# A change to a kernel

A Trainium2 kernel in raw Bass. Each change is traced through the code before it is run; then its result is given, and at the end why.

## The inputs

The reference program's inputs, by name, type and shape:

~~~text
x: float32 [64, 256, 256]
adj: float32 [256, 256]
L0_gnn_W1: float32 [256, 512]
L0_gnn_W2: float32 [512, 1024]
L0_gnn_W3: float32 [1024, 256]
L1_gnn_W1: float32 [256, 128]
L1_gnn_b1: float32 [128]
L1_gnn_W2: float32 [128, 256]
L1_gnn_b2: float32 [256]
~~~

## The kernel

This version passes the check below. Parts that the changes do not touch are left out, as marked.

~~~python
import collections
from collections import namedtuple
from contextlib import ExitStack
import concourse.bass as bass
from concourse import mybir
F32 = mybir.dt.float32
ALU = mybir.AluOpType
ACT = mybir.ActivationFunctionType
AX = mybir.AxisListType
P = 128
N = 256
NB = N // P
# ... lines 13 to 28 left out
def gnn_spectral_kernel(nc, x, adj, g_w1, g_w2, g_w3, s_w1, s_b1, s_w2, s_b2, out):
    B = x.shape[0]
    F = x.shape[2]
# ... lines 32 to 39 left out
    with ExitStack() as ctx:
# ... lines 41 to 140 left out
        hid = sb("hid", [P, 2, NB, H1])
# ... lines 142 to 144 left out
        res = sb("res", [P, 2, NB, F])
# ... lines 146 to 184 left out
        unit, evac, x1_ready, x1_saved = sem("unit"), sem("evac"), sem("x1_ready"), sem("x1_saved")
# ... lines 186 to 194 left out
        w1sum = sb("w1sum", [P, 4, N])
        primer = sb("primer", [P, len(FROM_ONE)])
        block = ctx.enter_context(nc.Block())
        def blocks(k0):
            return range(1 if k0 + 1 >= P else 0, NB)
        def columns(k0):
            return max(k0, P) if k0 + 1 >= P else k0 + 1
        GROUPS = [(n, n + 1, 11, 0.54) for n in range(11)]
        GROUPS += [(11, 12, 12, 0.54), (12, 13, 12, 0.54), (13, 21, 12, 0.54), (21, 22, 13, 0.54)]
        WITH_STEPS = GROUPS[-1][1]
        FIRST_STEP = [sum((b - a) * n for a, b, n, _ in GROUPS[:g]) for g in range(len(GROUPS))]
# ... lines 206 to 214 stand in the diff
            units = [("hid", j, q) for j in range(2) for q in range(NB)]
# ... lines 216 to 229 stand in the diff
        FULL, LATE, ENDING = plan(), late_plan(1), late_plan(0)
        PERIOD, LATE_PERIOD = len(FULL.units), len(LATE.units)
        LATE_P = LATE.at["P1", 0, 0]
        LATE_HID = [(j, q) for j in range(2) for q in range(NB)]
        BANK_OF = {"H1": 1, "H5": 3, "H2": 0, "H6": 1, "H7": 1, "H3": 3, "H4": 1, "agg": 1}
        BANK_OF.update({p + n: 0 if n in "1674" else 1 for p in "PG" for n in "1567324"})
        def late_bank(unit):
            stage, j, q = unit
            if stage in ("agg2", "res"):
                return {"agg2": (2, 1, 0, 3), "res": (2, 0)}[stage][2 * q + j]
            return BANK_OF[stage] + 2 * j
        def bank_of(plan_, i):
            return ring[i % 4 if plan_ is FULL else late_bank(plan_.units[i])]
        def emptied(plan_, i):
            units = LATE.units + plan_.units
# ... lines 245 to 251 stand in the diff
            return LATE_PERIOD * pair + (PERIOD - LATE_PERIOD) * FIRST_LATE + 2 + len(LATE_HID)
# ... lines 253 to 259 stand in the diff
        def beside(steps, share, parts):
            filled = [([], []) for _ in range(steps)]
            total, done = sum(size for _, _, size in parts), 0
            for i, m, size in parts:
                step, place = divmod(done * steps / total, 1)
                filled[int(step)][int(place >= share)].append((i, m))
                done += size
            return filled
        def w1_block(f, c):
            return w1[:, f, N * c:N * c + N]
        def node_block(n):
            return h[:, (n - 1) // 2, (n - 1) % 2, :]
        def hid_block(name):
            j, c = {"C11": (0, 0), "C12": (0, 1), "C21": (1, 0), "C22": (1, 1)}[name]
            return hid[:, j, :, N * c:N * c + N]
# ... lines 275 to 286 left out
        def left_sum(n, half):
            return (hid[:, n - 1, half, :].rearrange("p (d n) -> p d n", d=2) if n < 3 else
# ... lines 289 to 295 left out
        def g3_kept(p):
            return {"G1": h2T[:, 0, 0, :].rearrange("p (m n) -> p m n", m=NB), "G6": proj[:, 0, :, :],
                    "G5": backT[:, 0, :].rearrange("p (m n) -> p m n", m=NB),
                    "G2": g3_block(0, 0), "G7": g3_block(1, 1), "G3": g3_block(0, 1), "G4": g3_block(1, 0)}[p]
# ... lines 300 to 310 left out
        ONTO = {"P6": "P1", "P3": "P5", "P7": "P6", "P4": "P7"}
        FINS = ADDS
        LEFTS = [(n, half) for n in (1, 2, 3, 4) for half in range(2)]
        HID_ADDS = (("C11", "H1", "H2"), ("C22", "H5", "H7"), ("C12", "H6", "H3"))
        G3_ADDS = (("G2", "G1"), ("G7", "G5"), ("G3", "G6"))
        POOL_ORDER = [("turn", n) for n in range(1, 5)] + [("add", n) for n in range(len(ADDS))]
        POOL_ORDER += [("left", n) for n in range(len(LEFTS))] + [("g3", n) for n in range(len(G3_ADDS))]
        LATE_ORDER = [("add", n) for n in range(len(ADDS))] + [("left", n) for n in range(len(LEFTS))]
        LATE_ORDER += [("nodes", n) for n in range(1, 5)] + [("g3", n) for n in range(len(G3_ADDS))]
        LATE_ORDER += [("hid", n) for n in range(len(HID_ADDS))]
        def needs(kind, n):
            at = FULL.at
            if kind == "unit":
                stage, j, q = FULL.units[n]
                out = [("evac", n - 4)] if n >= 4 else []
                out += [("evac", 2 * j + 1)] if stage == "agg2" else []
                if q == 0 and j == 0:
# ... lines 328 to 334 stand in the diff
                return [("add", n)]
            if kind == "turn":
                return [("evac", at["agg2", 1, min(n - 1, 1)])]
            if kind == "add":
                return [("evac", at[LAST_OF[ADDS[n][0]], ADDS[n][1], 0])]
# ... lines 340 to 346 stand in the diff
            first, last, size = {}, {}, collections.Counter()
            for s, slot in enumerate(filled):
                for place in range(2):
                    for i, m in slot[place]:
                        first.setdefault(i, s)
                        last[i] = s
            for i, _, part in WORK:
                size[i] += part
            total = sum(size.values())
            lines = {"pe": [("unit", i) for i in range(PERIOD)], "pool": list(POOL_ORDER),
                     "evac": [("evac", i) for i in range(PERIOD)], "fin": [("fin", n) for n in range(len(FINS))]}
            free = dict.fromkeys(("pe", "pool", "act"), 0.0)
            began, ended, slots = {}, {}, {}
            while any(lines.values()):
                ready = []
                for line, events in lines.items():
                    if events and all(x in ended for x in needs(*events[0])):
                        engine = "act" if line in ("evac", "fin") else line
                        start = max([free[engine]] + [ended[x] + 0.1 for x in needs(*events[0])])
                        ready.append((start, line != "fin", line, engine))
# ... lines 367 to 373 stand in the diff
                if kind == "unit":
                    assert all(x <= first[n] for x in behind), (event, steps)
                    slots[event] = last[n]
                elif kind == "evac":
                    slots[event] = last[n]
                else:
                    wanted = int((start + 0.4) // tau) if kind == "fin" else int(max(start - 3.2, 0) // tau)
                    slots[event] = max(behind + [min(wanted, steps - 1)])
            by_slot = [[] for _ in range(steps)]
            pool_turns = [[] for _ in range(steps)]
            latest = 0
            for event in sorted(began, key=began.get):
# ... lines 386 to 390 left out
            early = [[e[1:] for e in es if e[0] <= s * tau + 2.2] for s, es in enumerate(by_slot)]
            late = [[e[1:] for e in es if e[0] > s * tau + 2.2] for s, es in enumerate(by_slot)]
# ... lines 393 to 395 left out
        HID_AFTER = {LATE.at["res", 0, 0]: 0, LATE.at["res", 1, 0]: 1, LATE.at["H4", 0, 0]: 2}
        ACT_ORDER = []
        for i in range(LATE_PERIOD):
            ACT_ORDER += [("evac", i)] + [("ln",) + x for x in LN_AFTER.get(i - LATE_P, [])]
            ACT_ORDER += [("fin", n) for n in FINS_AFTER.get(i - LATE_P, [])] + [("hidfin", HID_AFTER[n]) for n in (i,) if n in HID_AFTER]
        SUMS_ORDER = [("turn", n) for n in range(1, 5)] + [(kind, j) for kind in ("mean", "scale") for j in range(2)]
        SUMS_ORDER += LATE_ORDER + [("x", j) for j in range(2)]
        def late_needs(event, bridge):
            kind, n, at = event[0], event[1], LATE.at
            if kind == "unit":
                stage, j, q = LATE.units[n] if n >= 0 else ("first", 0, 0)
                if n < 0:
                    return []
                out = [("evac", emptied(LATE, n))] if emptied(LATE, n) >= 0 else []
                if stage == "agg2" and bridge:
                    out += [("evac", 2 * j - 3)]
                if stage == "agg":
                    out += [("ln", 2, j)]
                if stage in ("H5", "H6", "H7", "H3"):
                    out += [("nodes", {"H5": 1, "H6": 2, "H7": 3, "H3": 4}[stage])]
                if q == 0 and j == 0:
# ... lines 417 to 423 stand in the diff
                return [("add" if kind == "fin" else "hid", n)]
            if kind == "ln":
                return [[], [("mean", event[2])], [("scale", event[2])]][n]
            if kind in ("mean", "scale"):
                return [("ln", int(kind == "scale"), n)]
            if kind == "turn":
                return [("evac", at["agg2", 1, 0])]
            if kind == "nodes":
                return [("evac", at["agg", 1, 0])]
            if kind == "hid":
                return [("evac", at[HID_ADDS[n][2], 0, 0])]
            if kind == "x":
                return [("evac", at["res", n, 0])]
            if kind == "add":
                return [("evac", at[LAST_OF[ADDS[n][0]], ADDS[n][1], 0])]
# ... lines 439 to 445 stand in the diff
            first, last, size = {}, {}, collections.Counter()
            for s, slot in enumerate(beside(steps, share, parts)):
                for i, m in slot[0] + slot[1]:
                    first.setdefault(i, s)
                    last[i] = s
            for i, _, part in parts:
                size[i] += part
            total = sum(size.values())
            lines = {"pe": [("unit", i) for i in sorted(size)], "pool": list(SUMS_ORDER),
                     "act": [("evac", i) for i in sorted(size) if i < 0] + ACT_ORDER}
            TOOK = {"ln": 0.8, "mean": 0.15, "scale": 0.5, "fin": 0.65, "hidfin": 0.65, "g3": 0.75, "nodes": 0.75}
            free = dict.fromkeys(lines, 0.0)
            began, ended, slots = {}, {}, {}
            while any(lines.values()):
                ready = []
                for engine, events in lines.items():
                    if events and all(x in ended for x in late_needs(events[0], bridge)):
                        ready.append((max([free[engine]] + [ended[x] + 0.1 for x in late_needs(events[0], bridge)]), engine))
                start, engine = min(ready)
                event = lines[engine].pop(0)
# ... lines 466 to 472 stand in the diff
                if kind == "unit":
                    assert all(x <= first[n] for x in behind), (event, steps)
                    slots[event] = last[n]
                else:
                    wanted = int((start if engine == "act" else max(start - 3.2, 0)) // tau)
                    slots[event] = max(behind + [min(wanted, steps - 1)])
            early, late, sums = ([[] for _ in range(steps)] for _ in range(3))
            latest = (0, 0)
            for event in [("evac", i) for i in sorted(size) if i < 0] + ACT_ORDER:
                s = slots[event]
                latest = max(latest, (s, int(began[event] > s * tau + 2.2)))
# ... lines 484 to 491 left out
        for (first, last, steps, _), k0 in zip(GROUPS, FIRST_STEP):
            assert last - first == 1 or steps % 2 == 0 and k0 + 1 >= P
        @block.sync
        def _(sp):
            sp.dma_start(adj_sb[:, :, :], adj.rearrange("(b p) n -> p b n", p=P)).then_inc(load_adj, 16)
            def load(dst, sems, pair):
                for j in range(2):
                    sp.dma_start(dst[:, j, :, :], xrows[bass.ds(2 * pair + j, 1), :, :, :]
                                 .rearrange("o p b f -> p (o b) f")).then_inc(sems[j], 16)
            def save_pair(pair):
                sp.wait_ge(x1_ready, 2 * pair + 3)
                for j in range(2):
                    sp.dma_start(x1rows[bass.ds(2 * pair + j, 1), :, :, :].rearrange("o p b f -> p (o b) f"),
                                 xres[:, j, :, :]).then_inc(x1_saved, 16)
                sp.wait_ge(x1_saved, 32 * pair + 32)
            load(xl, load_xl, 0)
            for dst, src, landed in ((w1, g_w1, load_w1), (w2, g_w2, load_w), (w3, g_w3, load_w), (v1, s_w1, load_w)):
                sp.dma_start(dst[:, :, :], src.rearrange("(b p) n -> p b n", p=P)).then_inc(landed, 16)
            sp.dma_start(v2[:, :], s_w2).then_inc(load_w, 16)
            sp.dma_start(c1[:, :], s_b1.rearrange("(p o) -> p o", o=1)).then_inc(load_w, 16)
            sp.dma_start(c2[:, :], s_b2.rearrange("(o n) -> o n", o=1).to_broadcast([P, F])).then_inc(load_w, 16)
            load(xres, load_xr, 0)
            sp.wait_ge(h_ready, 2)
            load(xl, load_xl, 1)
            with sp.Fori(0, PAIRS - 2) as t:
                sp.wait_ge(h_ready, 2 * t + 4)
                load(xl, load_xl, t + 2)
                save_pair(t)
                load(xres, load_xr, t + 1)
            def load_one(b, slot):
                sp.dma_start(xin[:, slot, :, :], x1rows[bass.ds(b, 1), :, :, :]
                             .rearrange("o p b f -> p (o b) f")).then_inc(load_x1[slot], 16)
            def store_one(b, slot):
                sp.wait_ge(fin_ready, b + 2)
                sp.dma_start(outrows[bass.ds(b, 1), :, :, :].rearrange("o p b f -> p (o b) f"),
                             xin[:, slot, :, :]).then_inc(stored, 16)
                sp.wait_ge(stored, 16 * b + 16)
            for b in range(SLOTS2 // 2):
                load_one(b, b)
            save_pair(PAIRS - 2)
            load(xres, load_xr, PAIRS - 1)
            sp.wait_ge(unit, before(PAIRS - 1, ENDING) + ENDING.at["G1", 0, 0])
            for b in range(SLOTS2 // 2, SLOTS2):
                load_one(b, b)
            save_pair(PAIRS - 1)
            with sp.Fori(0, B // SLOTS2 - 1) as t:
                for s in range(SLOTS2):
                    store_one(SLOTS2 * t + s, s)
                    load_one(SLOTS2 * (t + 1) + s, s)
            for s in range(SLOTS2):
                store_one(B - SLOTS2 + s, s)
        @block.gpsimd
        def _(pool):
            pool.memset(ones[:, :], 1.0).then_inc(consts, 1)
            pool.memset(below[:, :, :], 1.0).then_inc(consts, 1)
            pool.memset(ident[:, :, :], 0.0).then_inc(consts, 1)
# ... lines 548 to 550 left out
            for i, value in enumerate((-1.0 / F, 1.0 / F, LN_EPS, -1.0)):
                pool.memset(coef[:, i, :], value).then_inc(consts, 1)
            for i, first in enumerate(FROM_ONE):
                pool.memset(primer[:, i:i + 1], 0.0).then_inc(first, 2 if first is evac else 1)
# ... lines 555 to 570 left out
            def ln_minus_mean(pair, j):
                st = stat[:, j, :, :]
                n = 2 * pair + j
                pool.wait_ge(ln_sum, n + 1)
                pool.tensor_tensor(st[:, 1, :], st[:, 0, :], coef[:, 0, :], ALU.mult).then_inc(ln_mean, 1)
            def ln_scale(pair, j):
                st = stat[:, j, :, :]
                n = 2 * pair + j
                pool.wait_ge(ln_sq, n + 1)
                pool.tensor_tensor(st[:, 3, :], st[:, 2, :], coef[:, 1, :], ALU.mult).then_inc(ln_p, 1)
                pool.wait_ge(ln_p, 4 * n + 1)
                pool.tensor_tensor(st[:, 3, :], st[:, 3, :], coef[:, 2, :], ALU.add).then_inc(ln_p, 1)
                pool.wait_ge(ln_p, 4 * n + 2)
                pool.tensor_tensor(st[:, 4, :], st[:, 3, :], mhalf[:, :], ALU.pow).then_inc(ln_p, 1)
                pool.wait_ge(ln_p, 4 * n + 3)
                pool.tensor_tensor(st[:, 5, :], st[:, 1, :], st[:, 4, :], ALU.mult).then_inc(ln_p, 1)
            def add_x(pair, j, plan_=FULL):
                pool.wait_ge(load_xr[j], 16 * pair + 16)
                pool.wait_ge(evac, before(pair, plan_) + plan_.at["res", j, 0] + 3)
                pool.tensor_tensor(xres[:, j, :, :], xres[:, j, :, :], res[:, j, :, :], ALU.add).then_inc(x1_ready, 1)
# ... lines 591 to 609 left out
            def sum_of_nodes(pair, n):
# ... lines 611 to 613 left out
                if n == 1:
                    pool.wait_ge(evac, before(pair - 1, LATE) + LATE.at["agg", 1, 0] + 3)
# ... lines 616 to 618 left out
            def add_hid(pair, n):
                name, other, block_ = HID_ADDS[n]
                pool.wait_ge(evac, before(pair - 1, LATE) + LATE.at[block_, 0, 0] + 3)
                pool.tensor_tensor(hid_block(name), hid_kept(other), hid_block(name), ALU.add).then_inc(hid_added, 1)
            def sum_of_moving(pair, n, plan_=FULL):
                a, b = {1: (agg2T[:, 1, 0:2, :], agg2T[:, 0, 0:2, :]), 2: (agg2T[:, 1, 2:4, :], moving_sum(1)),
                        3: (agg2T[:, 1, 2:4, :], agg2T[:, 1, 0:2, :]), 4: (agg2T[:, 0, 2:4, :], moving_sum(2))}[n]
                pool.wait_ge(evac, before(pair, plan_) + plan_.at["agg2", 1, 1 if n > 1 and plan_ is FULL else 0] + 3)
# ... lines 627 to 629 left out
            def add_products(pair, n, plan_=FULL):
                name, half = ADDS[n]
                block_ = hid2_block(name, half)
                other = kept({"C12": "P6", "C22": "P5", "C11": "P1"}[name], half)
                pool.wait_ge(evac, before(pair, plan_) + plan_.at[LAST_OF[name], half, 0] + 3)
                pool.tensor_tensor(block_, other, block_, ALU.add).then_inc(added, 1)
            def sum_of_left(pair, n, plan_=FULL):
# ... lines 637 to 641 left out
                elif part == 2:
                    pool.wait_ge(fin, len(FINS) * pair + 5 + half)
                    pool.wait_ge(left_ready, len(LEFTS) * pair + 1 + half)
                    ins = pool.tensor_tensor(left_sum(2, half), left_sum(1, half), c11, ALU.subtract)
                elif part == 3:
                    pool.wait_ge(fin, len(FINS) * pair + 5 + half)
                    ins = pool.tensor_tensor(left_sum(3, half), c11, c12, ALU.subtract)
                else:
                    pool.wait_ge(evac, before(pair, plan_) + plan_.at["P4", half, 0] + 3)
                    pool.wait_ge(left_ready, len(LEFTS) * pair + 3 + half)
                    ins = pool.tensor_tensor(left_sum(4, half), c21, left_sum(2, half), ALU.subtract)
# ... lines 653 to 659 stand in the diff
                    sum_of_moving(pair, n, plan_)
                elif kind == "add":
                    add_products(pair, n, plan_)
                elif kind == "left":
                    sum_of_left(pair, n, plan_)
                elif kind == "hid":
                    add_hid(pair + 1, n)
                elif kind == "nodes":
                    sum_of_nodes(pair + 1, n)
                elif kind == "mean":
                    ln_minus_mean(pair + 1, n)
                elif kind == "scale":
                    ln_scale(pair + 1, n)
                elif kind == "x":
# ... lines 674 to 680 left out
            def pool_steps(t, first_step, k0, steps, pool_turns, plan_):
                for s in range(steps):
                    keep_reflector(first_step + s, blocks(k0 + s)[0])
                    if plan_ is FULL and s in LN_AT:
                        ln_minus_mean(t + 1, LN_AT.index(s))
                    if plan_ is FULL and s - 2 in LN_AT:
# ... lines 687 to 701 left out
                if plan_ is FULL:
# ... lines 703 to 751 left out
            def pair_sums(pair, more, plan_=LATE):
                for kind, n in SUMS_ORDER:
                    if more or kind not in ("mean", "scale", "nodes", "hid"):
                        in_turn(pair, kind, n, plan_)
                    if not more and (kind, n) == ("left", len(LEFTS) - 1):
                        for s in range(2):
                            ln2_scalars(0, s)
            with pool.Fori(WITH_STEPS, PAIRS - 1) as t:
                pair_sums(t, True)
            pair_sums(PAIRS - 1, False, ENDING)
            for s in range(2):
                ln2_scalars(1, s)
            with pool.Fori(2, PAIRS) as t:
# ... lines 765 to 767 left out
        def _(act):
# ... lines 769 to 781 left out
                for b in range(NB):
                    ins = act.activation(h[:, j, b, :], xl[:, j, b, :], ACT.Square,
                                         bias=stat[:, j, 1, b:b + 1], accum_out=stat[:, j, 2, b:b + 1])
                ins.then_inc(ln_sq, 1)
            def ln_apply(pair, j):
                act.wait_ge(ln_p, 4 * (2 * pair + j) + 4)
                for b in range(NB):
                    ins = act.activation(h[:, j, b, :], xl[:, j, b, :], ACT.Relu,
                                         bias=stat[:, j, 5, b:b + 1], scale=stat[:, j, 4, b:b + 1])
                ins.then_inc(h_ready, 1)
            LN = (ln_sums, ln_squares, ln_apply)
# ... lines 793 to 803 stand in the diff
                    dst = {"agg": aggT[:, j, :, :], "hid": hid[:, j, q:q + 1, :], "agg2": agg2T[:, j, 2 * q % H1B:2 * q % H1B + 2, :],
                           "res": res[:, j, :, :]}[stage].rearrange("p a n -> p (a n)")
                act.wait_ge(unit, before(pair, plan_) + i + 1)
                if stage == "res":
                    act.wait_ge(x1_ready, 2 * pair + 1)
                if (stage, j) == ("P7", 0):
                    act.wait_ge(turn_s, 4 * pair + 4)
                act.activation(dst, bank, ACT.Relu if stage in ("hid", "H4", "P4") else ACT.Copy).then_inc(evac, 1)
            def finish(pair, n):
                act.wait_ge(added, len(ADDS) * pair + n + 1)
                block_ = hid2_block(*FINS[n]).rearrange("p a n -> p (a n)")
                act.activation(block_, block_, ACT.Relu).then_inc(fin, 1)
            def finish_hid(pair, n):
                act.wait_ge(hid_added, len(HID_ADDS) * (pair - FIRST_LATE - 1) + n + 1)
                block_ = hid_block(HID_ADDS[n][0])
                act.activation(block_, block_, ACT.Relu).then_inc(hid_fin, 1)
            def evacuate_first(n):
                j, q = LATE_HID[n]
                act.wait_ge(unit, before(FIRST_LATE) + n + 1)
                act.activation(hid[:, j, q, :], ring[n][:, :], ACT.Relu).then_inc(evac, 1)
            def event(pair, plan_, kind, n, j=0):
                if kind == "evac" and n < 0:
                    evacuate_first(n + len(LATE_HID))
                elif kind == "evac":
                    evacuate(pair, n, plan_)
                elif kind == "ln":
                    LN[n](pair + 1, j)
                elif kind == "hidfin":
# ... lines 832 to 842 left out
            for j in range(2):
                act.wait_ge(unit, j + 1)
                act.activation(aggT[:, j, :, :].rearrange("p a n -> p (a n)"), ring[2 + j][:, :],
                               ACT.Copy).then_inc(evac, 1)
            def act_steps(t, first_step, k0, steps, early_events, late_events, plan_):
                for s in range(steps):
# ... lines 849 to 851 left out
                    for j, at in enumerate(LN_AT):
                        if plan_ is FULL and 0 <= s - at < 6 and (s - at) % 2 == 0:
# ... lines 854 to 856 left out
            for (first, last, steps, share), k0 in zip(GROUPS, FIRST_STEP):
                early_events, late_events, _ = slots_of(first, steps, share)
# ... lines 859 to 869 left out
            def save_join(n):
# ... lines 871 to 873 left out
                elif n < 2 * TREE:
                    ins = act.activation(Tt[:, :, :, :].rearrange("p o a n -> p (o a n)"), ps[1][:, :], ACT.Copy)
                elif n == 2 * TREE:
                    ins = act.activation(Rn[:, :], ps[0][:, 0:N], ACT.Copy, scale=-1.0)
                elif n == 2 * TREE + 1:
                    ins = act.activation(QT[:, :, :].rearrange("p a n -> p (a n)"), ps[1][:, :], ACT.Copy)
                elif n == 2 * TREE + 2:
                    ins = act.activation(M2[:, :], ps[0][:, 0:N], ACT.Copy)
                elif n == 2 * TREE + 3:
# ... lines 883 to 893 left out
            def pair_body(pair, more, joins=False, norms=False, plan_=LATE):
                for i, (stage, j, q) in enumerate(plan_.units):
                    if joins and 0 <= i - REFLECTORS_AT < JOINS:
                        save_join(i - REFLECTORS_AT)
                    evacuate(pair, i, plan_)
                    for part_of_ln, j_ in LN_AFTER.get(i - LATE_P, []) if more else []:
                        LN[part_of_ln](pair + 1, j_)
                    for n in FINS_AFTER.get(i - LATE_P, []):
                        finish(pair, n)
                    if more and i in HID_AFTER:
                        finish_hid(pair + 1, HID_AFTER[i])
# ... lines 905 to 911 stand in the diff
            pair_body(FIRST_ROUND, True, True)
            with act.Fori(FIRST_ROUND + 1, PAIRS - 2) as t:
                pair_body(t, True)
            pair_body(PAIRS - 2, True, norms=True)
            pair_body(PAIRS - 1, False, plan_=ENDING)
            def save_turned(pair):
                for j in range(2):
                    act.wait_ge(turned, 2 * pair + j + 1)
                    act.activation(h2T[:, j, :, :].rearrange("p a n -> p (a n)"), p2[j][0][:, :],
                                   ACT.Copy).then_inc(turned_saved, 1)
            def save_back(pair):
# ... lines 923 to 925 left out
            def second(pair, q, more):
                if more > 0:
                    save_turned(pair + 1)
                save_back(pair)
                if more > 1:
# ... lines 931 to 936 left out
            for q in range(SLOTS2 // 2):
                second(PAIRS - SLOTS2 // 2 + q, q, SLOTS2 // 2 - 1 - q)
        @block.vector
        def _(dve):
# ... lines 941 to 980 left out
            def householder_two(k, p_here, p_last):
# ... lines 982 to 986 left out
                half, inv_len, h_, beta, inv_h, _, twice, uq = (sc[:, i:i + 1] for i in range(1, 9))
# ... lines 988 to 1014 left out
                at(dve.tensor_scalar(h_, top, beta, beta, ALU.add, ALU.mult))
# ... lines 1016 to 1018 left out
                at(dve.reciprocal(inv_h, h_))
# ... lines 1020 to 1042 left out
            def householder_one(k, p_here, p_last):
# ... lines 1044 to 1048 left out
                half, inv_len, h_, beta, inv_h, _, twice, uq = (sc[:, i:i + 1] for i in range(1, 9))
# ... lines 1050 to 1071 left out
                at(dve.tensor_scalar(h_, top, beta, beta, ALU.add, ALU.mult))
# ... lines 1073 to 1075 left out
                at(dve.reciprocal(inv_h, h_))
# ... lines 1077 to 1104 left out
            for (first, last, steps, _), k0 in zip(GROUPS, FIRST_STEP):
# ... lines 1106 to 1137 left out
            def sturm_counts(pts, W, bank):
# ... lines 1139 to 1141 left out
                inverse = bank[:, 0:2 * W].rearrange("p (d w) -> p d w", d=2)
                held, total, left, met = (bank[:, 2 * widest + widest * i:2 * widest + widest * i + W] for i in range(4))
# ... lines 1144 to 1161 left out
                for g in range(TWO_WAY):
                    for c in range(ROUNDS_OF):
# ... lines 1164 to 1173 left out
                        for d, off in ((0, i), (1, N - 2 - i)):
                            dve.wait_ge(sturm_v, inverse_made[d])
                            pivot_made[d] = at(dve.scalar_tensor_tensor(
                                left if (i, d) == (P - 1, 0) else there[:, d, :], inverse[:, d, :], ne2[:, off:off + 1], there[:, d, :],
                                ALU.mult, ALU.add))
                    counted = at(dve.scalar_tensor_tensor(signs, piv[g % 2], 0.0, signs, ALU.is_lt, ALU.add))
                down, up_ = left, piv[(TWO_WAY - 1) % 2][:, ROUNDS_OF - 1, 1, :]
# ... lines 1181 to 1240 left out
            for i in range(N - 1):
                for d, lane in enumerate(chains):
# ... lines 1243 to 1245 left out
                for d, (lane, off) in enumerate(zip(chains, (i, N - 2 - i))):
# ... lines 1247 to 1250 left out
            for a, n in ((0, P), (1, P - 1)):
                for d, lane in enumerate(chains):
# ... lines 1253 to 1255 left out
            for a, n in ((0, P), (1, P - 1)):
                for d, lane in enumerate(chains):
# ... lines 1258 to 1407 left out
            def body(pair, q, more, turn):
# ... lines 1409 to 1412 left out
                if more:
# ... lines 1414 to 1422 left out
                if more:
# ... lines 1424 to 1431 left out
            for q in range(SLOTS2 // 2):
                body(PAIRS - SLOTS2 // 2 + q, q, q < SLOTS2 // 2 - 2, B // SLOTS2 - 1)
        @block.tensor
        def _(pe):
# ... lines 1436 to 1442 left out
            def row(dst, col, bl):
                for b in bl:
                    ins = pe.transpose(dst[:, P * b:P * b + P], col(b).to_broadcast([P, P]), ident[:, 0, 0:P])
# ... lines 1446 to 1448 left out
            def group(dst, terms):
                return [(dst, a, b, n == 0, n == len(terms) - 1) for n, (a, b) in enumerate(terms)]
            def unit_matmuls(i, plan_=FULL):
                stage, j, q = plan_.units[i]
                bank = bank_of(plan_, i)
                half = [bank[:, 0:N], bank[:, N:2 * N]]
# ... lines 1455 to 1457 left out
                if stage == "hid":
                    return group(bank[:, :], [(aggT[:, j, f, P * q:P * q + P], w1[:, f, :]) for f in range(FB)])
                if stage[0] == "H":
                    left, right = {"H1": (aggT[:, 0, 0, :], w1_block(0, 0)), "H2": (aggT[:, 0, 1, :], w1_block(1, 0)),
# ... lines 1462 to 1464 left out
                    return [(half[m], left[:, P * m:P * m + P], right, "P" + stage[1] not in ONTO and m == 0, True)
                            for m in range(NB)]
                if stage == "agg2":
                    return sum([group(half[c], [(hid[:, j, b, P * (2 * q + c):P * (2 * q + c) + P], weightT[:, b, :])
                                                for b in range(NB)]) for c in range(2)], [])
                if stage[0] == "P":
                    b11, b12, b21, b22 = (agg2T[:, c, 2 * k:2 * k + 2, :] for k in range(2) for c in range(2))
                    left, right = {"P1": (w2_block(j, 0, 0), b11), "P2": (w2_block(j, 0, 1), b21),
                                   "P3": (weight_sum(j, 4), b22), "P4": (w2_block(j, 1, 1), moving_sum(4)),
                                   "P5": (weight_sum(j, 1), moving_sum(1)), "P6": (weight_sum(j, 2), moving_sum(2)),
                                   "P7": (weight_sum(j, 3), moving_sum(3))}[stage]
                    return [(half[c], left[:, d, P * c:P * c + P], right[:, d, :],
                             stage not in ONTO and (c, d) == (0, 0), d == 1) for c in range(2) for d in range(2)]
                if stage[0] == "G":
                    left = {"G1": lambda h_: hid2_block("C11", h_), "G2": lambda h_: hid2_block("C21", h_),
                            "G4": lambda h_: hid2_block("C22", h_), "G5": lambda h_: left_sum(1, h_),
                            "G6": lambda h_: left_sum(2, h_), "G7": lambda h_: left_sum(3, h_),
                            "G3": lambda h_: left_sum(4, h_)}[stage]
                    right = {"G1": lambda h_: w3_block(0, 0, h_), "G2": lambda h_: w3_block(1, 0, h_),
# ... lines 1484 to 1492 stand in the diff
                stage, j, q = plan_.units[i]
                if plan_ is FULL:
                    pe.wait_ge(evac, before(pair) + i - 4 + 3)
                    if stage == "hid" and q == 0 and isinstance(pair, int) and pair == 0:
                        pe.wait_ge(evac, 3 + j)
                    if stage == "agg2":
                        pe.wait_ge(evac, before(pair) + plan_.at["hid", j, NB - 1] + 3)
                else:
                    from_hid = isinstance(pair, int) and pair == FIRST_LATE and emptied(plan_, i) < 0
                    pe.wait_ge(evac, before(pair, plan_) + (2 if from_hid else emptied(plan_, i) + 3))
                    if stage in ("H5", "H6", "H7", "H3"):
                        pe.wait_ge(node_sum, 4 * (pair + 1 - FIRST_LATE) + {"H5": 1, "H6": 2, "H7": 3, "H3": 4}[stage])
                    if (stage, j, q) == ("agg2", 1, 0) and not from_hid:
                        pe.wait_ge(evac, before(pair - 1, LATE) + LATE.at["H4", 0, 0] + 3)
                    elif stage == "agg2" and not from_hid:
# ... lines 1508 to 1512 left out
                if (stage, j) == ("P1", 0):
                    pe.wait_ge(load_w, 16 * 6)
                if stage in ("P5", "P6", "P7", "P3"):
                    pe.wait_ge(sums_ready, S_TURNS.index(({"P5": 1, "P6": 2, "P7": 3, "P3": 4}[stage], j)) + 1)
                if (stage, j) == ("G1", 0):
                    pe.wait_ge(fin, len(FINS) * pair + len(FINS))
                if (stage, j) == ("G2", 0):
                    pe.wait_ge(evac, before(pair, plan_) + plan_.at["P4", 1, 0] + 3)
                if stage in ("G6", "G7", "G3") and j == 0:
                    pe.wait_ge(sums_ready, 2 * len(S_TURNS))
                    pe.wait_ge(left_ready, len(LEFTS) * pair + {"G6": 4, "G7": 6, "G3": 8}[stage])
# ... lines 1524 to 1530 stand in the diff
                mms = unit_matmuls(i, plan_)
                for dst, a, b, start, stop in mms[first:last]:
                    ins = pe.matmul(dst, a, b, start=start, stop=stop, skip_group_check=plan_.units[i][0][0] in "HPG")
                if last == len(mms):
                    ins.then_inc(unit, 1)
            def first_hid(n, m):
                j, q = LATE_HID[n]
                if m == 0:
                    pe.wait_ge(evac, before(FIRST_LATE) + n - 4 + 3)
                ins = pe.matmul(ring[n][:, :], aggT[:, j, m, P * q:P * q + P], w1[:, m, :], start=m == 0, stop=m == FB - 1)
                if m == FB - 1:
                    ins.then_inc(unit, 1)
# ... lines 1543 to 1547 left out
            def whole(pair, i, plan_=FULL):
                work(pair, i, 0, len(unit_matmuls(i, plan_)), plan_)
            def step_x(k, bl, bank):
                pe.wait_ge(col_ready, k + 1)
                row(bank, lambda b: col[:, b:b + 1], bl).then_inc(xrow, 1)
# ... lines 1553 to 1556 left out
            for j in range(2):
                pe.wait_ge(h_ready, j + 1)
                for dst, a, b, start, stop in unit_matmuls(FULL.at["agg", j, 0]):
                    ins = pe.matmul(dst, a, b, start=start, stop=stop)
                ins.then_inc(unit, 1)
# ... lines 1562 to 1590 left out
            for n, (b, a) in enumerate(((0, 0), (1, 0), (1, 1))):
                ins = pe.transpose(ps[2][:, P * n:P * n + P], V[:, b, P * a:P * a + P], ident[:, 0, 0:P])
            ins.then_inc(gram_v, 1)
            for i in range(LATE_PERIOD):
                whole(WITH_STEPS, i, LATE)
            for i in range(LATE_PERIOD):
                if i == COUNTS_AT:
# ... lines 1598 to 1602 left out
                whole(WITH_STEPS + 1, i, LATE)
# ... lines 1604 to 1624 left out
            def first_rows(_):
                pe.wait_ge(t_saved, 2 * TREE)
                pe.matmul(ps[0][:, 0:N], Tt[:, 0, 0, :], VT[:, 0:2, :].rearrange("p a n -> p (a n)"), start=True, stop=True).then_inc(t_made, 1)
            def first_applied(_):
# ... lines 1629 to 1633 left out
            def second_rows(_):
                pe.wait_ge(t_saved, 2 * TREE + 2)
                pe.matmul(ps[0][:, 0:N], V[:, 1, P:2 * P], QT[:, 1, :], start=True, stop=True).then_inc(t_made, 1)
            def second_solved(_):
                pe.wait_ge(t_saved, 2 * TREE + 3)
                pe.matmul(ps[0][:, N:2 * N], Tt[:, 0, 1, :], M2[:, :], start=True, stop=True).then_inc(t_made, 1)
            def second_applied(_):
# ... lines 1641 to 1645 left out
            for i in range(LATE_PERIOD):
                if 0 <= i - REFLECTORS_AT < JOINS:
                    part, arg = joins[i - REFLECTORS_AT]
                    part(arg)
                whole(FIRST_ROUND, i, LATE)
            with pe.Fori(FIRST_ROUND + 1, PAIRS - 2) as t:
                for i in range(LATE_PERIOD):
                    whole(t, i, LATE)
            def product(bank, lhs, rhs):
                for m in range(NB):
                    for b in range(NB):
                        ins = pe.matmul(bank[:, N * m:N * m + N], lhs[:, b, P * m:P * m + P], rhs[:, b, :],
# ... lines 1658 to 1681 left out
            def eigenvectors(_):
# ... lines 1683 to 1690 left out
            BETWEEN = dict(zip(REFINE_AT, between))
            BETWEEN[TURN_AT] = (turn_z, 1)
            BETWEEN[VECTORS_AT] = (eigenvectors, 0)
            for n in range(LATE_PERIOD + len(ENDING.units)):
# ... lines 1695 to 1697 left out
                if n < LATE_PERIOD:
                    whole(PAIRS - 2, n, LATE)
                else:
                    whole(PAIRS - 1, n - LATE_PERIOD, ENDING)
            def run(mms):
                for dst, a, b, start, stop in mms:
                    ins = pe.matmul(dst, a, b, start=start, stop=stop)
                return ins
            def turn_features(pair, s, start=False):
                for j in range(2):
                    if start and j:
                        pe.wait_ge(evac, before(PAIRS - 1, ENDING) + len(ENDING.units) + 2)
# ... lines 1710 to 1715 left out
            def second(pair, s, more):
# ... lines 1717 to 1726 left out
                if more:
# ... lines 1728 to 1739 left out
            with pe.Fori(0, PAIRS // 2 - 1) as t:
                for s in range(2):
                    second(2 * t + s, s, True)
            for s in range(2):
                second(PAIRS - 2 + s, s, s == 0)
_INS = ["x", "adj", "L0_gnn_W1", "L0_gnn_W2", "L0_gnn_W3", "L1_gnn_W1", "L1_gnn_b1", "L1_gnn_W2", "L1_gnn_b2"]
_OUTS = [((64, 256, 256), "float32")]
def kernel(**inputs):
# ... lines 1748 to 1757 left out
    for i, (shape, dtype) in enumerate(_OUTS):
# ... lines 1759 to 1763 left out
~~~

## The check

Each version is built for the chip and then run in the instruction-level simulator with its race detector on. The run must end, and the outputs must be finite and agree with the reference within bounds. A version can fail by a data race, a semaphore race, a deadlock, NaN or inf, wrong values, a read of memory that it has not written, or a refusal by the build. The simulator fills memory that was never written with NaN and refuses most reads of bytes that still belong to an earlier tile.

## Change 1, to the kernel above

~~~diff
--- before.py
+++ after.py
@@ -206,9 +206,9 @@
         TAIL = range(FIRST_STEP[-1] + (GROUPS[-1][1] - GROUPS[-1][0]) * GROUPS[-1][2], LAST)
         PAIRS = B // 2
         FIRST_LATE = 1
-        COUNTS_AT, REFLECTORS_AT = 37, 3
-        REFINE_AT, TURN_AT, VECTORS_AT = (34, 37, 42, 45, 48, 50, 53), 75, 76
-        NORMS_AT = 31
+        COUNTS_AT, REFLECTORS_AT = 30, 3
+        REFINE_AT, TURN_AT, VECTORS_AT = (27, 29, 34, 38, 41, 43, 46), 61, 62
+        NORMS_AT = 25
         FIRST_ROUND = WITH_STEPS + 2
         Plan = namedtuple("Plan", "units at")
         def plan():
@@ -216,14 +216,14 @@
             units += [("agg2", j, q) for q in range(H1B // 2) for j in range(2)]
             units += [(p, half, 0) for p in ("P1", "P5", "P6", "P3", "P7", "P2", "P4") for half in range(2)]
             units += [("agg", j, 0) for j in range(2)]
-            units += [(p, m, 0) for p in ("G1", "G2", "G6", "G5", "G7", "G3", "G4") for m in range(NB)]
+            units += [(p, 0, 0) for p in ("G1", "G2", "G6", "G5", "G7", "G3", "G4")]
             units += [("res", j, 0) for j in range(2)]
             return Plan(units, {n: i for i, n in enumerate(units)})
         def late_plan(next_pair):
             units = [("agg2", 0, 0), ("agg2", 1, 1), ("agg2", 0, 1), ("agg2", 1, 0)]
             units += [(p, half, 0) for p in ("P1", "P5", "P6", "P3", "P7", "P2", "P4") for half in range(2)]
             units += [("agg", j, 0) for j in range(2)] * next_pair
-            units += [(p, m, 0) for p in ("G1", "G2", "G6", "G5", "G7", "G3", "G4") for m in range(NB)]
+            units += [(p, 0, 0) for p in ("G1", "G2", "G6", "G5", "G7", "G3", "G4")]
             units += [("H1", 0, 0), ("H5", 0, 0), ("H2", 0, 0), ("H6", 0, 0)] * next_pair + [("res", 0, 0)]
             units += [("H7", 0, 0), ("H3", 0, 0)] * next_pair + [("res", 1, 0)] + [("H4", 0, 0)] * next_pair
             return Plan(units, {n: i for i, n in enumerate(units)})
@@ -245,7 +245,7 @@
             mine = late_bank(units[LATE_PERIOD + i])
             return max(n for n in range(LATE_PERIOD + i) if late_bank(units[n]) == mine) - LATE_PERIOD
         SIZE = {"hid": 4, "G1": 1, "G2": 1, "G3": 1, "G4": 1, "G5": 1, "G6": 1, "G7": 1}
-        WORK = [(i, m, SIZE.get(st, 2)) for i, (st, _, _) in enumerate(FULL.units) for m in range(2 if st == "hid" else 4)]
+        WORK = [(i, m, SIZE.get(st, 2)) for i, (st, _, _) in enumerate(FULL.units) for m in range({"hid": 2, "G": 8}.get(st if st == "hid" else st[0], 4))]
         def before(pair, plan_=FULL):
             if plan_ is FULL:
                 return PERIOD * pair + 2
@@ -253,7 +253,7 @@
         def plan_of(pair):
             return LATE if pair >= FIRST_LATE else FULL
         LATE_WORK = [(i, m, 1 if st[0] == "G" else 2) for i, (st, _, _) in enumerate(LATE.units)
-                     for m in range(2 if st[0] == "H" else 4)]
+                     for m in range({"H": 2, "G": 8}.get(st[0], 4))]
         BRIDGE = [(n - len(LATE_HID), m, 4) for n in range(len(LATE_HID)) for m in range(FB)]
         def work_of(pair):
             return WORK if pair < FIRST_LATE else BRIDGE * (pair == FIRST_LATE) + LATE_WORK
@@ -328,7 +328,7 @@
                     out += {"P5": [("turn", 1)], "P6": [("turn", 2)], "P7": [("turn", 3)], "P4": [("turn", 4)],
                             "G1": [("fin", len(FINS) - 1)], "G2": [("evac", at["P4", 1, 0])], "G6": [("left", 3)],
                             "G7": [("left", 5)], "G3": [("left", 7)], "res": [("g3", 2)]}.get(stage, [])
-                return out + ([("evac", at["G4", 1, 0])] if (stage, j) == ("res", 1) else [])
+                return out + ([("evac", at["G4", 0, 0])] if (stage, j) == ("res", 1) else [])
             if kind == "evac":
                 return [("unit", n)] + ([("turn", 4)] if FULL.units[n][:2] == ("P7", 0) else [])
             if kind == "fin":
@@ -340,7 +340,7 @@
             if kind == "left":
                 part, half = LEFTS[n]
                 return [("fin", 2 + half) if part == 1 else ("evac", at["P4", half, 0]) if part == 4 else ("fin", 4 + half)]
-            return [("evac", at[G3_ADDS[n][0], 1, 0])]
+            return [("evac", at[G3_ADDS[n][0], 0, 0])]
         def placed(steps, share):
             filled = beside(steps, share, WORK)
             tau = 62.0 / steps
@@ -367,7 +367,7 @@
                 start, _, line, engine = min(ready)
                 kind, n = event = lines[line].pop(0)
                 took = {"unit": size[n] * 62.0 / total if kind == "unit" else 0, "g3": 0.75, "fin": 0.65,
-                        "evac": 0.35 if kind == "evac" and FULL.units[n][0][0] == "G" else 0.65}.get(kind, 1.35)
+                        "evac": 0.45 if kind == "evac" and FULL.units[n][0][0] == "G" else 0.65}.get(kind, 1.35)
                 began[event], ended[event] = start, start + took
                 free[engine] = start + took
                 behind = [slots[x] for x in needs(kind, n) if x in slots]
@@ -417,7 +417,7 @@
                     out += {"P5": [("turn", 1)], "P6": [("turn", 2)], "P7": [("turn", 3)], "P4": [("turn", 4)],
                             "G1": [("fin", len(FINS) - 1)], "G2": [("evac", at["P4", 1, 0])], "G6": [("left", 3)],
                             "G7": [("left", 5)], "G3": [("left", 7)], "res": [("g3", 2)]}.get(stage, [])
-                return out + ([("evac", at["G4", 1, 0])] if (stage, j) == ("res", 1) else [])
+                return out + ([("evac", at["G4", 0, 0])] if (stage, j) == ("res", 1) else [])
             if kind == "evac":
                 return [("unit", n)] + ([("turn", 4)] if n == at["P7", 0, 0] else [])
             if kind in ("fin", "hidfin"):
@@ -439,7 +439,7 @@
             if kind == "left":
                 part, half = LEFTS[n]
                 return [("fin", 2 + half) if part == 1 else ("evac", at["P4", half, 0]) if part == 4 else ("fin", 4 + half)]
-            return [("evac", at[G3_ADDS[n][0], 1, 0])]
+            return [("evac", at[G3_ADDS[n][0], 0, 0])]
         def late_placed(steps, share, bridge):
             parts = work_of(FIRST_LATE if bridge else FIRST_LATE + 1)
             tau = 62.0 / steps
@@ -466,7 +466,7 @@
                 kind, n = event[:2]
                 took = size[n] * 62.0 / total if kind == "unit" else TOOK.get(kind, 0.65 if kind == "evac" else 1.35)
                 if kind == "evac" and n >= 0 and LATE.units[n][0][0] == "G":
-                    took = 0.35
+                    took = 0.45
                 began[event], ended[event] = start, start + took
                 free[engine] = start + took
                 behind = [slots[x] for x in late_needs(event, bridge) if x in slots]
@@ -653,7 +653,7 @@
                 ins.then_inc(left_ready, 1)
             def add_g3(pair, n, plan_=FULL):
                 block_, other = G3_ADDS[n]
-                pool.wait_ge(evac, before(pair, plan_) + plan_.at[block_, 1, 0] + 3)
+                pool.wait_ge(evac, before(pair, plan_) + plan_.at[block_, 0, 0] + 3)
                 pool.tensor_tensor(g3_kept(block_), g3_kept(other), g3_kept(block_), ALU.add).then_inc(g3_added, 1)
             def in_turn(pair, kind, n, plan_=FULL):
                 if kind == "turn":
@@ -793,11 +793,11 @@
             def evacuate(pair, i, plan_=FULL):
                 stage, j, q = plan_.units[i]
                 whole_bank = bank_of(plan_, i)
-                bank = whole_bank[:, 0:P] if stage[0] == "G" else whole_bank[:, :]
+                bank = whole_bank[:, 0:N] if stage[0] == "G" else whole_bank[:, :]
                 if stage[0] == "H":
                     dst, bank = hid_kept(stage), bank.rearrange("p (m n) -> p m n", m=NB)
                 elif stage[0] == "G":
-                    dst = g3_kept(stage)[:, j, :]
+                    dst, bank = g3_kept(stage), bank.rearrange("p (m n) -> p m n", m=NB)
                 elif stage[0] == "P":
                     dst = kept(stage, j).rearrange("p a n -> p (a n)")
                 else:
@@ -905,7 +905,7 @@
                     if norms and i == NORMS_AT:
                         act.wait_ge(z_root_in, 1)
                         act.activation(nrm[:, 1, :], nrm[:, 0, :], ACT.Sqrt).then_inc(z_root, 1)
-                    if not more and (stage, j) == ("G5", 1):
+                    if not more and stage == "G5":
                         normalise(0, 0)
             with act.Fori(WITH_STEPS, FIRST_ROUND) as t:
                 pair_body(t, True)
@@ -1484,9 +1484,9 @@
                              "G3": lambda h_: w3_block(1, 1, h_), "G4": lambda h_: w3_sum(4, h_),
                              "G5": lambda h_: w3_sum(1, h_), "G6": lambda h_: w3_sum(2, h_),
                              "G7": lambda h_: w3_sum(3, h_)}[stage]
-                    return [(bank[:, 0:P], left(h_)[:, d, P * j:P * j + P], right(h_)[:, d, :],
-                             "P" + stage[1] not in ONTO and (h_, d) == (0, 0), (h_, d) == (1, 1))
-                            for h_ in range(2) for d in range(2)]
+                    return [(bank[:, P * m:P * m + P], left(h_)[:, d, P * m:P * m + P], right(h_)[:, d, :],
+                             "P" + stage[1] not in ONTO and (m, h_, d) == (0, 0, 0), (h_, d) == (1, 1))
+                            for m in range(NB) for h_ in range(2) for d in range(2)]
                 return sum([group(half[m], [(weightT[:, b, P * m:P * m + P], g3[:, j, b, :]) for b in range(NB)])
                             for m in range(NB)], [])
             def unit_waits(pair, i, plan_=FULL):
@@ -1524,7 +1524,7 @@
                 if (stage, j) == ("res", 0):
                     pe.wait_ge(g3_added, len(G3_ADDS) * pair + len(G3_ADDS))
                 if (stage, j) == ("res", 1):
-                    pe.wait_ge(evac, before(pair, plan_) + plan_.at["G4", 1, 0] + 3)
+                    pe.wait_ge(evac, before(pair, plan_) + plan_.at["G4", 0, 0] + 3)
             def work(pair, i, first, last, plan_=FULL):
                 if first == 0:
                     unit_waits(pair, i, plan_)
~~~

### Trace

1. Hunks in diff order.
 - The constants COUNTS_AT, REFINE_AT, TURN_AT, VECTORS_AT and NORMS_AT move to smaller unit indices.
 - `plan()` and `late_plan()` list each G product once instead of once per m. Unit indices, PERIOD and every `evac`/`unit` count follow.
 - WORK and LATE_WORK give a G unit 8 matmuls.
 - `needs`, `late_needs`, `add_g3` and the res waits name `at[..., 0, 0]`; model times go from 0.35 to 0.45.
 - `evacuate` copies 256 columns of the bank into the whole of `g3_kept(stage)`.
 - `normalise(0, 0)` keys on `stage == "G5"`.
 - The G matmuls loop over m into `bank[:, P*m:P*m+P]`, with a start flag only for m = 0, h_ = 0, d = 0.

2. Counts. `late_plan` lists q in 0..1 and j in 0..1 for agg2, which agrees with H1B = 4. FULL was hid 4 + agg2 4 + P 14 + agg 2 + G 14 + res 2 = 40 and becomes 33. LATE was 43 and becomes 36; ENDING was 34 and becomes 27. The difference PERIOD − LATE_PERIOD stays −3, and `before` computes from both lengths, so it remains consistent in the late plan. FULL indices are now hid 0–3, agg2 4–7, P 8–21, agg 22–23, G1 24, G2 25, G6 26, G5 27, G7 28, G3 29, G4 30, res 31–32.

3. Old `at["G4", 1, 0]` keys. Does any printed line still use m = 1 for a G? `needs`, `late_needs`, `add_g3` and `unit_waits` were all changed. SP uses `ENDING.at["G1", 0, 0]`, which exists. No printed KeyError remains.

4. Matmul count. A G unit makes m 2 × h_ 2 × d 2 = 8 matmuls, and WORK says `"G": 8`. `work` signals `unit` when `last == len(mms)`. The counts agree. LATE_WORK has 8 as well.

5. Start flag inside one bank. G1: m = 0 starts and m = 1 writes columns 128–255 with no start. The Trainium skill on PSUM says the first flag clears the bits of the whole 2 KiB bank and an unflagged matmul overwrites where bits are clear. The m = 1 half therefore overwrites, then accumulates. This idiom is sound within one unit.

6. Evacuation shape. `bank[:, 0:N]` viewed as [128, 2, 128] matches `g3_kept("G1")`, rearranged with m = NB. `hid_kept` uses the same form. G1 to G7 all hold both m halves, and `add_g3` waits on the single evacuation, so every byte it adds is written.

7. Late banks. BANK_OF gives 0 to G1, G6, G7 and G4, and 1 to G2, G5 and G3; j is 0. `ONTO` has G6 onto G1, G7 onto G6 and G4 onto G7, all bank 0, and G3 onto G5, both bank 1. G2 in bank 1 is emptied before G5 starts, because `emptied` takes the latest unit with the same bank. The late chains hold.

8. Full-plan banks. `ring[i % 4 if plan_ is FULL ...]` is unchanged. Before, G1 sat at 24, 25 and G6 at 28, 29, four apart, so the chain stayed in one bank. Does it now? G1 is 24, ring 0; G6 is 26, ring 2. G6 has no start flag, and ring 2 was last written by agg unit 22. That bank's bits are set, so G6 adds onto the old agg sums rather than onto G1. G7 is 28, ring 0, and adds onto G1 without G6. G5 is 27, ring 3, and G3 is 29, ring 1, which adds onto G2. `g3` of pair 0 is therefore wrong. Pair 0 is the one FULL pair, as FIRST_LATE = 1, and its result reaches x1 and the output. Wrong values follow on every schedule.

9. Bank reuse within FULL. Unit i waits `before(pair) + i - 4 + 3`, which is the evacuation of unit i − 4, in the same ring slot. Unit 26 waits for 22 and unit 32 for 28. No race arises there.

10. Crossing out of FULL. `first_hid(n, 0)` waits `before(FIRST_LATE) + n - 4 + 3`, and `before(1)` as FULL is 33 + 2 = 35. With the primer's 2 and two agg evacuations, evac reaches 5 + u after unit u. For n = 0 the wait is evac ≥ 34, met once unit 29 is emptied. It then writes `ring[0]`. Before, PERIOD 40 made the awaited unit 36, 36 % 4 = 0, the last holder of ring 0. Now ring 0's last holder is unit 32, ("res", 1), since 32 % 4 = 0. Its evacuation makes evac 37, three past the wait. For n = 1, 2, 3 the awaited units are 30, 31, 32 and the ring holders 29, 30, 31, so those are covered.

11. Does anything else order ACT's read of ring 0 for unit 32 before `first_hid(0, 0)`? `late_needs` returns `[]` for first units, so the placer adds no constraint, and BRIDGE puts n = −4, m = 0 first in slot 0 of the next group. Unit 32's evacuation falls in the last step of the 11-step group; with tau about 5.6 its modelled start is near 62, later than 10·tau + 2.2, so it is a late event on ACT. The reflector chain between passes through DVE; whether it passes through ACT after that event lies in lines left out. PE waits printed for `first_hid` name only evac. The Trainium skill on PSUM says a TensorE write and a ScalarE read in the same bank and quadrant need a semaphore, and the one present is three short.

12. Build assertions. `assert all(x <= first[n] ...)` could be affected by the shorter spacing between G units in the late model. A late G takes about 8·62/260 = 1.9 µs against an evacuation of 0.45, so the emptied bank is normally ready. No failure follows from the printed lines.

13. Weighing. Wrong values in pair 0 are certain, yet they are compared only after the run. The unordered write to ring 0 is met during the run, at the start of pair 1, and the race detector is on. Hidden ordering through the reflector steps is the one thing that could leave wrong values as the first sign. The forecast is a data race on ring 0, with wrong values next.

Verdict before the run: it fails with a data race (chance of passing: 3 in 100).

### Result

The version failed with a data race.

~~~text
PsumBankConflict: PSUM bank conflict (core 0): PE WRITE(ps4) and the earlier Activation READ(ps4) both use PSUM bank 4, partitions 0-31, and nothing orders them: the earlier instruction is Activation instruction #88 and engine PE is only synchronized with Activation instructions through #86.
Prior Instruction I-3004 : ACT Activation wait:S[x1_ready]>=1 out=[dt.float32@res_set+512:[[1024, 128], [1, 512]]] in=[dt.float32@ps4_set:[[512, 128], [1, 512]], 0, 1, 0] func=ActivationFunctionType.Copy  update:S[evac]++1
Current Instruction I-24128 :  PE Matmult wait:S[evac]>=34 out=[dt.float32@ps4_set:[[512, 128], [1, 512]]] in=[dt.float32@w1_set:[[1024, 128], [1, 512]], dt.float32@aggT_set:[[1024, 128], [1, 128]]] start_tensor_calc=True stop_tensor_calc=False tile_size=(128, 128) tile_position=(0, 0) 
~~~

## Trying a fix

Steps 10 and 11 found it: `ps4` is `ring[0]`, Activation #88 empties ("res", 1), and PE's `S[evac]>=34` knows only #86. Step 8's broken G chains share the origin, `i % 4`. Banks, reuse waits and the `first_hid` wait must follow one full-plan map.

~~~diff
--- before.py
+++ after.py
@@ -240,5 +240,12 @@
             return BANK_OF[stage] + 2 * j
         def bank_of(plan_, i):
-            return ring[i % 4 if plan_ is FULL else late_bank(plan_.units[i])]
+            return ring[full_bank(i) if plan_ is FULL else late_bank(plan_.units[i])]
+        def full_bank(i):
+            stage, j, _ = FULL.units[i]
+            if stage[0] == "G":
+                return late_bank(FULL.units[i])
+            return 2 + j if stage == "res" else i % 4
+        def full_emptied(i):
+            return i - (2 if FULL.units[i][0][0] == "G" else 4)
         def emptied(plan_, i):
             units = LATE.units + plan_.units
@@ -323,5 +330,5 @@
             if kind == "unit":
                 stage, j, q = FULL.units[n]
-                out = [("evac", n - 4)] if n >= 4 else []
+                out = [("evac", full_emptied(n))] if n >= 4 else []
                 out += [("evac", 2 * j + 1)] if stage == "agg2" else []
                 if q == 0 and j == 0:
@@ -1493,5 +1500,5 @@
                 stage, j, q = plan_.units[i]
                 if plan_ is FULL:
-                    pe.wait_ge(evac, before(pair) + i - 4 + 3)
+                    pe.wait_ge(evac, before(pair) + full_emptied(i) + 3)
                     if stage == "hid" and q == 0 and isinstance(pair, int) and pair == 0:
                         pe.wait_ge(evac, 3 + j)
@@ -1537,5 +1544,6 @@
                 j, q = LATE_HID[n]
                 if m == 0:
-                    pe.wait_ge(evac, before(FIRST_LATE) + n - 4 + 3)
+                    held = max(i for i in range(PERIOD) if full_bank(i) == n)
+                    pe.wait_ge(evac, before(FIRST_LATE) + held - PERIOD + 3)
                 ins = pe.matmul(ring[n][:, :], aggT[:, j, m, P * q:P * q + P], w1[:, m, :], start=m == 0, stop=m == FB - 1)
                 if m == FB - 1:
~~~

G1, G6, G7, G4 share `ring[0]` and G2, G5, G3 `ring[1]`, each waiting for the evacuation two units back; res takes rings 2 and 3. `first_hid(0, 0)` then waits for evac 35, after unit 30. The new risk is a deadlock when G6 waits for G1 inside one reflector step, but unit 5 already waits for evacuation 3 at the same places. Left-out schedule lines may hide a second fault; passing is likelier. Chance of passing: 80 in 100.

The patched version passed the check.

The patch cures both faults: the run ends without a race and the values agree, though nothing ran on a chip. "`S[evac]>=34` knows only #86" misreads the message: 34 is met by unit 29, one evacuation before #86. PE held 35 from the res 1 wait, so the decisive edit moves res 1 to `ring[3]`. The G products give up the four-bank rotation, and G1 and G2 wait beyond their need.

## Why change 1 failed

`first_hid` restarts at `ring[0]`, and its wait for unit PERIOD + n - 4 names that bank's last holder under `i % 4` only if PERIOD is a multiple of 4. PERIOD 40 protected it.

A matmul without start that is meant to accumulate must meet its own partial sum; G1 and G6 were four units apart before.

On a chip the results could be wrong: the Trainium skill's PSUM page says that accesses to one bank and quadrant that overlap in time are not arbitrated, raise an error and mostly give the reader wrong data.

The trace in hindsight. The forecast was right. Step 10 decided it: its wait, unit, holder and count recount correctly. Step 11 rested on left-out reflector lines for any hidden ordering; the message settles that nothing orders the pair. It did not count that PE already held evac >= 35 from the res 1 wait in `unit_waits`, so the wait is three counts short, as the step says, while what PE knows falls two ACT instructions short.

Step 8's second fault holds by the code, but the failing run stopped before its values were compared. Its sentence that the bits are set, so that G6 adds onto the old agg sums, is not borne out: the matmuls of agg are left out. If they start each half of the bank as those of res do, the second start clears the bits of columns 0 to 255, and G6 overwrites there. Either way G6 does not meet the sum of G1. The patched version lacks it: `full_bank` puts G6 in the bank of G1, G7 and G4 after it, and G3 in the bank of G5. Its values agree with the reference.

To carry over. When a change alters how many units a plan holds, and banks are chosen by unit index modulo 4, recheck that the period stays a multiple of 4 for any follow-on code that restarts the ring at slot 0 and derives its waits from the unit index, and that units accumulating onto one another stay a multiple of 4 apart with no other unit's write to that bank between them. Otherwise name the banks in a map and make the reuse waits agree with it.
